# Causal attention tail: reordering the last head group's sum spreading, value products and projections, with its own PSUM bank for the final part and a two-slot reciprocal buffer

A Trainium2 kernel in raw Bass, reviewed for correctness before it was run.

## The reference

~~~python
import numpy as np
import jax
import jax.numpy as jnp
def _softmax(x, axis=-1):
    return jax.nn.softmax(x, axis=axis)
def _gelu(x):
    return jax.nn.gelu(x, approximate=True)
def _silu(x):
    return jax.nn.silu(x)
def _sigmoid(x):
    return jax.nn.sigmoid(x)
def _layernorm(x, axis=-1, eps=1e-05):
    m = jnp.mean(x, axis=axis, keepdims=True)
    v = jnp.var(x, axis=axis, keepdims=True)
    return (x - m) / jnp.sqrt(v + eps)
def _scatter_add(tgt, idx, src, axis=0):
    return tgt.at[idx].add(src)
def _segment_sum(src, seg, n):
    return jax.ops.segment_sum(src, seg, n)
kernel_name = 'mk_perceiver_d1_seqx_r4_c975f2'
def setup_inputs(seed: int=0):
    np.random.seed(seed)
    _w = jnp.asarray
    def _rec_inputs():
        import jax
        import jax.numpy as jnp
        _rk = jax.random.key(seed)
        x = -0.0003929 + 0.9999 * jax.random.normal(jax.random.fold_in(_rk, 1), (1, 256, 256), jnp.float32)
        _lenS = 256 - jax.random.randint(jax.random.fold_in(_rk, 7), (1,), 0, max(1, 256 // 4) + 1, jnp.int32)
        _lenS2 = 4096 - jax.random.randint(jax.random.fold_in(_rk, 8), (1,), 0, max(1, 4096 // 4) + 1, jnp.int32)
        _ctx_1024P = jax.random.normal(jax.random.fold_in(_rk, 11), (1, 16, 256), jnp.float32)
        _ctx_1024c = jax.random.dirichlet(jax.random.fold_in(_rk, 511), 0.3 * jnp.ones((16,), jnp.float32), (1, 4096))
        _ctx_1024t = jnp.einsum('bsk,bkd->bsd', _ctx_1024c, _ctx_1024P)
        _ctx_1024t = _ctx_1024t * jax.lax.rsqrt(jnp.mean(jnp.square(_ctx_1024t)) + 1e-12) * 0.953939
        ctx_1024 = 2.81802e-05 + 1.00001 * (_ctx_1024t + 0.3 * jax.random.normal(jax.random.fold_in(_rk, 611), (1, 4096, 256), jnp.float32))
        return (x, ctx_1024)
    x, ctx_1024 = _rec_inputs()
    def _L0_xattn_setup():
        import jax, jax.numpy as jnp
        import numpy as np
        B, SQ, SV, D = (8, 512, 512, 256)
        key = jax.random.key(seed)
        kq, kv = jax.random.split(key)
        query = jax.random.normal(kq, (B, SQ, D), dtype=jnp.float32)
        value = jax.random.normal(kv, (B, SV, D), dtype=jnp.float32)
        return {'query': query, 'value': value}
    _L0_xattn_all = _L0_xattn_setup()
    _L0_xattn_in = {k: v for k, v in _L0_xattn_all.items() if k in ()}
    del _L0_xattn_all
    def _L0_attn_setup():
        import math
        import jax, jax.numpy as jnp
        import numpy as np
        N_EMBD = 256
        N_HEAD = 16
        HEAD_DIM = N_EMBD // N_HEAD
        def alibi_slopes(n_heads):
            start = 2.0 ** (-2.0 ** (-(math.log2(n_heads) - 3)))
            return np.array([start * start ** i for i in range(n_heads)], dtype=np.float32)
        key = jax.random.key(seed)
        k1, k2, k3 = jax.random.split(key, 3)
        B, T, C = (2, 512, N_EMBD)
        x = jax.random.normal(k1, (B, T, C), dtype=jnp.float32)
        w_attn = jax.random.normal(k2, (3 * C, C), dtype=jnp.float32) * (1.0 / math.sqrt(C))
        w_proj = jax.random.normal(k3, (C, C), dtype=jnp.float32) * (1.0 / math.sqrt(C))
        return {'x': x, 'w_attn': w_attn, 'w_proj': w_proj}
    _L0_attn_all = _L0_attn_setup()
    _L0_attn_in = {k: v for k, v in _L0_attn_all.items() if k in ('w_attn', 'w_proj')}
    del _L0_attn_all
    def _L0_ffn_setup():
        import jax, jax.numpy as jnp
        import numpy as np
        B, T, C, H, E = (4, 512, 256, 512, 8)
        CAPACITY_FACTOR = 1.0
        key = jax.random.key(seed)
        ks = jax.random.split(key, 5)
        scale = 0.02
        return {'x': jax.random.normal(ks[0], (B, T, C), dtype=jnp.float32), 'Wg': jax.random.normal(ks[1], (E, C), dtype=jnp.float32) * scale, 'W1': jax.random.normal(ks[2], (E, H, C), dtype=jnp.float32) * scale, 'W2': jax.random.normal(ks[3], (E, C, H), dtype=jnp.float32) * scale, 'W3': jax.random.normal(ks[4], (E, H, C), dtype=jnp.float32) * scale}
    _L0_ffn_all = _L0_ffn_setup()
    _L0_ffn_in = {k: v for k, v in _L0_ffn_all.items() if k in ('Wg', 'W1', 'W2', 'W3')}
    del _L0_ffn_all
    return {'x': x, 'ctx_1024': ctx_1024, 'L0_attn_w_attn': _L0_attn_in['w_attn'], 'L0_attn_w_proj': _L0_attn_in['w_proj'], 'L0_ffn_Wg': _L0_ffn_in['Wg'], 'L0_ffn_W1': _L0_ffn_in['W1'], 'L0_ffn_W2': _L0_ffn_in['W2'], 'L0_ffn_W3': _L0_ffn_in['W3']}
def reference(x, ctx_1024, L0_attn_w_attn, L0_attn_w_proj, L0_ffn_Wg, L0_ffn_W1, L0_ffn_W2, L0_ffn_W3):
    import jax
    import jax.numpy as jnp
    def _L0_xattn_ref(query, value):
        import jax, jax.numpy as jnp
        import numpy as np
        B, SQ, SV, D = (8, 512, 512, 256)
        scores = jnp.einsum('bqd,bkd->bqk', query, value)
        distribution = jax.nn.softmax(scores, axis=-1)
        attention = jnp.einsum('bqk,bkd->bqd', distribution, value)
        return attention
    def _L0_attn_ref(x, w_attn, w_proj):
        import math
        import jax, jax.numpy as jnp
        import numpy as np
        N_EMBD = 256
        N_HEAD = 16
        HEAD_DIM = N_EMBD // N_HEAD
        def alibi_slopes(n_heads):
            start = 2.0 ** (-2.0 ** (-(math.log2(n_heads) - 3)))
            return np.array([start * start ** i for i in range(n_heads)], dtype=np.float32)
        B, T, C = x.shape
        H, D = (N_HEAD, HEAD_DIM)
        qkv = x @ w_attn.T
        q, k, v = jnp.split(qkv, 3, axis=-1)
        q = q.reshape(B, T, H, D).transpose(0, 2, 1, 3)
        k = k.reshape(B, T, H, D).transpose(0, 2, 1, 3)
        v = v.reshape(B, T, H, D).transpose(0, 2, 1, 3)
        att = jnp.einsum('bhqd,bhkd->bhqk', q, k) * (1.0 / math.sqrt(D))
        pos = jnp.arange(T)
        rel = pos[None, :] - pos[:, None]
        slopes = jnp.asarray(alibi_slopes(H))[:, None, None]
        causal = rel <= 0
        bias = jnp.where(causal, slopes * rel, -jnp.inf)
        att = att + bias[None]
        att = jax.nn.softmax(att, axis=-1)
        y = jnp.einsum('bhqk,bhkd->bhqd', att, v)
        y = y.transpose(0, 2, 1, 3).reshape(B, T, C)
        return y @ w_proj.T
    def _L0_ffn_ref(x, Wg, W1, W2, W3):
        import jax, jax.numpy as jnp
        import numpy as np
        B, T, C, H, E = (4, 512, 256, 512, 8)
        CAPACITY_FACTOR = 1.0
        b, t, c = x.shape
        e = Wg.shape[0]
        n = b * t
        capacity = max(1, int(CAPACITY_FACTOR * n / e))
        x_flat = x.reshape(n, c)
        scores = (x_flat @ Wg.T).T
        top_vals, token_idx = jax.lax.top_k(scores, capacity)
        token_w = jax.nn.softmax(top_vals, axis=-1)
        xg = x_flat[token_idx]
        h = jax.nn.silu(jnp.einsum('eic,ehc->eih', xg, W1)) * jnp.einsum('eic,ehc->eih', xg, W3)
        y = jnp.einsum('eih,ech->eic', h, W2) * token_w[..., None]
        out = jnp.zeros_like(x_flat).at[token_idx.reshape(-1)].add(y.reshape(-1, c))
        return out.reshape(b, t, c)
    x = x + _L0_xattn_ref(_layernorm(x, axis=-1), ctx_1024)
    x = x + _L0_attn_ref(_layernorm(x, axis=-1), L0_attn_w_attn, L0_attn_w_proj)
    x = x + _L0_ffn_ref(_layernorm(x, axis=-1), L0_ffn_Wg, L0_ffn_W1, L0_ffn_W2, L0_ffn_W3)
    return x
_drawn_inputs = setup_inputs
def setup_inputs(seed=0):
    import zlib
    import numpy as np
    out = dict(_drawn_inputs(seed))
    spreads = {}
    factors = {'L0_ffn_Wg': 8.0, 'L0_ffn_W1': 8.0, 'L0_ffn_W2': 8.0, 'L0_ffn_W3': 8.0}
    for name, (base, spread) in spreads.items():
        noise = np.random.default_rng([zlib.crc32(name.encode()), seed]).standard_normal(out[name].shape)
        drawn = base * np.exp(spread * noise) if base else spread * noise
        out[name] = jnp.asarray(drawn.astype(out[name].dtype))
    for name, factor in factors.items():
        out[name] = (out[name] * factor).astype(out[name].dtype)
    return out
~~~

## The kernel before

This version passed the check below.

Parts that the change does not touch are left out, as marked.

~~~python
from contextlib import ExitStack
import concourse.bass as bass
import concourse.mybir as mybir
FP32 = mybir.dt.float32
FP32R = mybir.dt.float32r
ALU = mybir.AluOpType
ACT = mybir.ActivationFunctionType
AX = mybir.AxisListType
P = 128
T, C, S = 256, 256, 4096
TB, KC = T // P, C // P
CH = 512
NCH = S // CH
L = NCH - 1
NT = CH // P
NH, HD = 16, 16
NG = NH // 4
HPT = P // HD
E, H, CAP = 8, 512, 32
KH = H // P
EG = E // 4
EPS = 1e-5
MASKED = -1e30
TAKEN = -3e38
SLOPES = [2.0 ** (-0.5 * (h + 1)) for h in range(NH)]
# ... lines 26 to 29 left out
NU = 3 * NG
def parts(p):
    return (p, 0, TB) if p < NG - 1 else (NG - 1, p - NG + 1, p - NG + 2)
def build(nc, x, ctx_t, ctx_v, w_qkv, w_proj, w_gate, w_up, w_down, out):
    es = ExitStack()
    with es:
        def sb(name, shape, dtype=FP32):
            return es.enter_context(nc.sbuf_tensor(name, shape, dtype))
# ... lines 38 to 41 left out
        def sem(name):
            return es.enter_context(nc.semaphore(name))
        x_sb = sb("x_sb", [P, TB, C])
        v_sb = sb("v_sb", [P, NCH, NT, C])
        wqkv_sb = sb("wqkv_sb", [P, KC, 3 * C])
        wproj_sb = sb("wproj_sb", [P, NG, C])
        wg_sb = sb("wg_sb", [P, KC, E])
        wup_sb = sb("wup_sb", [P, E, 2, KC, H])
        wdn_sb = sb("wdn_sb", [P, E, KH, C])
        kT = wdn_sb[:, :, :, :].rearrange("p e k c -> p (e k c)").rearrange("p (i k s) -> p i k s", i=NCH, k=KC)
        ident = sb("ident", [P, P])
        power = sb("power", [P, 1])
        headmask = sb("headmask", [P, HPT])
        slot_no = sb("slot_no", [P, CAP])
        ones_row = sb("ones_row", [E, T])
        stats = sb("stats", [P, TB, 6])
        meanvar = sb("meanvar", [P, TB, 2])
        vareps = sb("vareps", [P, TB])
        rstd = sb("rstd", [P, TB])
        xn = sb("xn", [P, TB, C])
        xnT = sb("xnT", [P, KC, T])
        negmax = sb("negmax", [P, TB, NCH])
        chunkneg = sb("chunkneg", [P, TB])
        shrink = sb("shrink", [P, TB, NCH])
        rowsum = sb("rowsum", [P, TB, NCH])
        denom = sb("denom", [P, TB])
        rdenom = sb("rdenom", [P, TB])
        acc = sb("acc", [P, TB, C])
        q_hi = sb("q_hi", [P, KC, T], FP32R)
        q_lo = sb("q_lo", [P, KC, T], FP32R)
        k_hi = sb("k_hi", [P, 2, KC, CH], FP32R)
        k_lo = sb("k_lo", [P, 2, KC, CH], FP32R)
        v_hi = sb("v_hi", [P, 2, NT, C], FP32R)
        v_lo = sb("v_lo", [P, 2, NT, C], FP32R)
        p_hi = sb("p_hi", [P, TB, NT, P], FP32R)
        p_lo = sb("p_lo", [P, TB, NT, P], FP32R)
        before_up = [wup_sb[:, 4:8].rearrange("p e w k h -> p (e w k h)"), 0]
        before_dn = [wdn_sb[:, 4:8].rearrange("p e k c -> p (e k c)"), 0]
        over_v = [v_sb[:, :, :, :].rearrange("p i n c -> p (i n c)"), 0]
        bias = carve(before_up, NH * 3 * P, "p (h k) -> p h k", h=NH)
        probs = before_up[0][:, before_up[1]:before_up[1] + TB * CH].rearrange("p (b k) -> p b k", b=TB)
        biased = carve(before_up, 3 * 512, "p (s k) -> p s k", s=3)
        aprobsT = carve(before_dn, 2 * 4 * 3 * P, "p (s h m q) -> p s h m q", s=2, h=4, m=3)
        y_T = carve(before_dn, NG * T, "p (g t) -> p g t", g=NG)
        kM = carve(over_v, NH * T, "p (h k) -> p h k", h=NH)
        k_plain = carve(over_v, 2 * T, "p (m t) -> p m t", m=2)
        vpad = carve(over_v, TB * NH * 32, "p (k h d) -> p k h d", k=TB, h=NH)
        aprobs = carve(over_v, 3 * 512, "p (s k) -> p s k", s=3)
        q_T = carve(over_v, 2 * T, "p (m t) -> p m t", m=2)
        nmax = sb("nmax", [P, NU, 4])
        asum = sb("asum", [P, NG, TB, 4])
        rsum = sb("rsum", [P, TB, 4])
        rwide = sb("rwide", [P, TB, 4, 32])
        r_T = sb("r_T", [P, T])
        rel = sb("rel", [P, 3 * P])
        scores = sb("scores", [E, T])
        work = sb("work", [E, T])
        top = sb("top", [E, CAP])
        negtop = sb("negtop", [E, 1])
        expd = sb("expd", [E, T])
        taken = sb("taken", [E, T])
        place = sb("place", [E, 2, T])
        wsum = sb("wsum", [E, 1])
        pw = sb("pw", [P, TB * E])
        over_v[1] = 0
        xn_hi, xn_lo = (q[:, :, :].rearrange("p k t -> p (k t)").rearrange("p (b c) -> p b c", b=TB)
                        for q in (q_hi, q_lo))
        onehot = p_hi[:, 0].rearrange("p n q -> p (n q)").rearrange("p (b n) -> p b n", b=TB)
        weighted = carve(over_v, TB * E * CAP, "p (b n) -> p b n", b=TB)
        scatter = carve(over_v, EG * TB * P, "p (g b t) -> p g b t", g=EG, b=TB)
        xg_T = carve(over_v, KC * E * CAP, "p (k n) -> p k n", k=KC)
        act = carve(over_v, EG * H, "p (g h) -> p g h", g=EG)
        h_T = carve(over_v, EG * KH * P, "p (g k n) -> p g k n", g=EG, k=KH)
        y_e = carve(over_v, EG * C, "p (g c) -> p g c", g=EG)
        x_out = carve(over_v, TB * C, "p (b c) -> p b c", b=TB)
        banks = [es.enter_context(nc.psum_tensor(f"bank{i}", [P, 512], FP32)) for i in range(8)]
        s_bank, t_bank, o_bank = banks[0:2], banks[4:6], banks[6:8]
        ln_ps = [banks[2 + b][:, 0:C].rearrange("p (k t) -> p k t", k=KC) for b in range(TB)]
        k_ps, q_ps = ([banks[i][:, 0:C].rearrange("p (m t) -> p m t", m=2) for i in pair] for pair in ((1, 6), (0, 5)))
        v_ps = [banks[i][:, 0:C] for i in (4, 7)]
        as_bank = [banks[0], banks[1], banks[6]]
        at_bank = [banks[7], banks[2]]
        y_ps = banks[4][:, 0:T]
        r_ps = banks[4][:, T:2 * T]
        proj_ps = [banks[3][:, 0:C], banks[5][:, 0:C]]
        router_ps = banks[0][0:E, 0:T]
        place_ps = [banks[1][:, 0:TB * E], banks[4][:, 0:TB * E]]
        xg_ps = [banks[3][:, 0:E * CAP], banks[2][:, 0:E * CAP]]
        scatter_ps = banks[0][:, :].rearrange("p (g b t) -> p g b t", g=EG, b=TB)
        up_ps = [[banks[4], banks[5]], [banks[6], banks[7]]]
        hT_ps = [banks[1], banks[0]]
        down_ps = [banks[2][:, 0:C], banks[3][:, 0:C]]
        moe_ps = [banks[4][:, 0:C], banks[5][:, 0:C]]
        x_loaded = sem("x_loaded")
        first_kT_loaded = sem("first_kT_loaded")
        first_v_loaded = sem("first_v_loaded")
        kT_loaded = sem("kT_loaded")
        v_loaded = sem("v_loaded")
        wqkv_loaded = sem("wqkv_loaded")
        wproj_loaded = sem("wproj_loaded")
        wg_loaded = sem("wg_loaded")
        wup_loaded = [sem(f"wup_loaded{g}") for g in range(EG)]
        wdn_loaded = [sem(f"wdn_loaded{g}") for g in range(EG)]
        out_stored = sem("out_stored")
        const_step = sem("const_step")
        ident_ready = sem("ident_ready")
        power_ready = sem("power_ready")
        consts_ready = sem("consts_ready")
        dve_step = sem("dve_step")
        vareps_ready = sem("vareps_ready")
        rstd_ready = sem("rstd_ready")
        xn_ready = sem("xn_ready")
        xnT_in_psum = sem("xnT_in_psum")
        xnT_ready = sem("xnT_ready")
        scores_ready = sem("scores_ready")
        chunkmax_ready = sem("chunkmax_ready")
        negmax_ready = sem("negmax_ready")
        probs_ready = sem("probs_ready")
        shrink_ready = sem("shrink_ready")
        probsT_in_psum = sem("probsT_in_psum")
        q_hi_ready = sem("q_hi_ready")
        q_lo_ready = sem("q_lo_ready")
        k_hi_ready = sem("k_hi_ready")
        first_k_lo_ready = sem("first_k_lo_ready")
        k_lo_ready = sem("k_lo_ready")
        v_hi_ready = sem("v_hi_ready")
        v_lo_ready = sem("v_lo_ready")
# ... lines 169 to 179 left out
        vzero_ready = sem("vzero_ready")
        kM_ready = [sem(f"kM_ready{g}") for g in range(NG)]
        rwide_ready = sem("rwide_ready")
        ascores_ready = sem("ascores_ready")
# ... lines 184 to 188 left out
        y_in_psum = sem("y_in_psum")
        y_T_ready = sem("y_T_ready")
        proj_ready = sem("proj_ready")
        router_in_psum = sem("router_in_psum")
# ... lines 193 to 220 left out
        def _(sync):
# ... lines 222 to 236 left out
            sync.dma_start(wdn_sb[:, 0:4], w_down[:, 0:4]).then_inc(wdn_loaded[0], 16)
            sync.wait_ge(aprobs_ready, NU)
            sync.dma_start(wup_sb[:, 4:8], w_up[:, 4:8]).then_inc(wup_loaded[1], 16)
            sync.wait_ge(proj_ready, TB)
# ... lines 241 to 246 left out
        def _(pool):
# ... lines 248 to 297 left out
            pool.wait_ge(v_lo_ready, NCH)
            nc.gpsimd.memset(vpad[:, :, :, HD:2 * HD], 0.0).then_inc(vzero_ready, 1)
            for b in range(TB):
                rstd_of(1, b)
            pool.wait_ge(k_plain_ready, TB)
            pool.wait_ge(consts_ready, 3)
            for g in (1, 3):
                for h in range(4 * g, 4 * g + 4):
                    nc.gpsimd.tensor_scalar(kM[:, h], k_plain[:, h // HPT], headmask[:, h % HPT:h % HPT + 1], None,
                                            ALU.mult).then_inc(kM_ready[g], 1)
            for b in range(TB):
                rstd_of(2, b)
# ... lines 310 to 313 left out
            nc.gpsimd.tensor_tensor(weighted[:, :, :].rearrange("p b (e j) -> p (b e) j", j=CAP),
                                    onehot.rearrange("p b (e j) -> p (b e) j", j=CAP).bitcast(FP32),
                                    pw[:, :].unsqueeze(2).to_broadcast([P, TB * E, CAP]),
                                    ALU.mult).then_inc(weighted_ready, 1)
        @block.vector
        def _(dve):
            steps = [0]
            def step(ins):
                steps[0] += 1
                ins.then_inc(dve_step, 1)
                dve.wait_ge(dve_step, steps[0])
            def norm_stats(b):
                step(nc.vector.bn_stats(stats[:, b], x_sb[:, b]))
                step(nc.vector.bn_aggr(meanvar[:, b], stats[:, b]))
                nc.vector.tensor_scalar(vareps[:, b:b + 1], meanvar[:, b, 1:2], EPS, None,
                                        ALU.add).then_inc(vareps_ready, 1)
            def norm_apply(n, b):
                dve.wait_ge(rstd_ready, TB * n + b + 1)
                nc.vector.tensor_scalar(xn[:, b], x_sb[:, b], meanvar[:, b, 0:1], rstd[:, b:b + 1], ALU.subtract,
                                        ALU.mult).then_inc(xn_ready, 1)
            dve.wait_ge(x_loaded, 16)
            for b in range(TB):
# ... lines 336 to 339 left out
            for k, ready in ((0, first_k_lo_ready), (1, k_lo_ready)):
# ... lines 341 to 343 left out
                dve.wait_ge(q_hi_ready, b + 1)
                cols = slice(b * P, (b + 1) * P)
                nc.vector.tensor_tensor(q_lo[:, :, cols], ln_ps[b], q_hi[:, :, cols].bitcast(FP32),
                                        ALU.subtract).then_inc(q_lo_ready, 1)
            def bias_heads(first, end):
                for h in range(first, end):
                    nc.vector.tensor_scalar(bias[:, h], rel[:, :], SLOPES[h], None, ALU.mult)
            dve.wait_ge(rel_ready, 2)
            bias_heads(0, NB0)
# ... lines 353 to 373 left out
            def next_out(i, b, turn=None, before=None):
# ... lines 375 to 379 left out
                nc.vector.scalar_tensor_tensor(denom[:, b:b + 1], denom[:, b:b + 1], shrink[:, b, bass.ds(i, 1)],
                                               rowsum[:, b, bass.ds(i, 1)], ALU.mult,
                                               ALU.add).then_inc(denom_ready, 1)
                dve.wait_ge(chunk_out_ready, turn + 1)
                dve.wait_ge(acc_ready, before + 1)
                nc.vector.scalar_tensor_tensor(acc[:, b], acc[:, b], shrink[:, b, bass.ds(i, 1)],
                                               o_bank[b][:, 0:C], ALU.mult, ALU.add).then_inc(acc_ready, 1)
            for b in range(TB):
                first_max(b)
# ... lines 389 to 411 left out
            def add_attention(b, turn):
                dve.wait_ge(denom_ready, turn + 1)
                step(nc.vector.reciprocal(rdenom[:, b:b + 1], denom[:, b:b + 1]))
                dve.wait_ge(acc_ready, turn + 1)
                step(nc.vector.scalar_tensor_tensor(x_sb[:, b], acc[:, b], rdenom[:, b:b + 1], x_sb[:, b], ALU.mult,
                                                    ALU.add))
            lo_of(L, 0)
            next_max(L, 1)
            next_out(L - 1, 1)
            lo_of(L, 1)
            next_out(L, 0)
            add_attention(0, 2 * L)
            norm_stats(0)
            next_out(L, 1)
            norm_apply(1, 0)
            add_attention(1, 2 * L + 1)
            norm_stats(1)
            norm_apply(1, 1)
            bias_heads(NB0, NH)
            dve.wait_ge(k_plain_ready, TB)
            dve.wait_ge(consts_ready, 3)
            def mask_k(g):
                for h in range(4 * g, 4 * g + 4):
                    nc.vector.tensor_scalar(kM[:, h], k_plain[:, h // HPT], headmask[:, h % HPT:h % HPT + 1], None,
                                            ALU.mult).then_inc(kM_ready[g], 1)
            def bias_unit(n):
                g, b, heads, keys = units(n)
                dve.wait_ge(ascores_ready, n + 1)
                if n >= 3:
                    dve.wait_ge(aprobs_ready, n - 2)
                for m, j in enumerate(heads):
                    at = (1 - b) * 2 * P
                    last = nc.vector.tensor_tensor_reduce(
                        out=biased[:, n % 3, m * keys:(m + 1) * keys], in0=as_bank[n % 3][:, m * keys:(m + 1) * keys],
                        in1=bias[:, 4 * g + j, at:at + keys], scale=-1.0, scalar=-MASKED, op0=ALU.add, op1=ALU.min,
                        accum_out=nmax[:, n, m:m + 1])
                last.then_inc(biased_ready, 1)
            def copy_q0(g):
                n = 3 * g
                dve.wait_ge(aprobsT_in_psum, n + 1)
                if g >= 2:
                    dve.wait_ge(y_in_psum, g - 1)
                nc.vector.tensor_copy(aprobsT[:, g % 2, :, 0], at_bank[n % 2][:, :].rearrange(
                    "p (h q) -> p h q", h=4)).then_inc(aprobsT_q0_ready, 1)
            def spread_sums(p):
                g, b0, b1 = parts(p)
                dve.wait_ge(aprobs_ready, 3 * g + (3 if b1 == TB else 1))
                step(nc.vector.reciprocal(rsum[:, b0:b1], asum[:, g, b0:b1]))
                if 0 < p < NG:
                    dve.wait_ge(y_in_psum, p)
                nc.vector.tensor_copy(rwide[:, b0:b1], rsum[:, b0:b1].unsqueeze(3).to_broadcast(
                    [P, b1 - b0, 4, 32])).then_inc(rwide_ready, 1)
            def normalize_y(p):
                g, b0, b1 = parts(p)
                cols = slice(b0 * P, b1 * P)
                dve.wait_ge(y_in_psum, p + 1)
                step(nc.vector.tensor_copy(r_T[:, cols], r_ps[:, cols]))
                nc.vector.tensor_tensor(y_T[:, g, cols], y_ps[:, cols], r_T[:, cols], ALU.mult).then_inc(y_T_ready, 1)
                if p < NG - 1:
                    dve.wait_ge(y_T_ready, p + 1)
            def add_projected(b):
                dve.wait_ge(proj_ready, b + 1)
                step(nc.vector.tensor_tensor(x_sb[:, b], proj_ps[b], x_sb[:, b], ALU.add))
                norm_stats(b)
            mask_k(0)
            for n in range(NU):
                bias_unit(n)
                if n == 1:
                    mask_k(2)
                if n % 3 == 2:
                    copy_q0(n // 3)
                if n >= 3 and n % 3 == 0:
                    spread_sums(n // 3 - 1)
                if n >= 5 and n % 3 == 2:
                    normalize_y(n // 3 - 1)
            spread_sums(NG - 1)
            spread_sums(NG)
            normalize_y(NG - 1)
            add_projected(0)
            normalize_y(NG)
            norm_apply(2, 0)
            add_projected(1)
            norm_apply(2, 1)
            dve.wait_ge(router_in_psum, 1)
            for r in range(CAP // 8):
                best = top[:, 8 * r:8 * r + 8]
                left = router_ps if r == 0 else work[:, :]
                step(nc.vector.max(best, left))
                if r == 0:
                    nc.vector.tensor_scalar(negtop[:, :], top[:, 0:1], -1.0, None, ALU.mult)
                step(nc.vector.match_replace(out=work[:, :], in_to_replace=best, in_values=left, imm_value=TAKEN))
                if r == 0:
                    nc.vector.tensor_copy(scores[:, :], router_ps).then_inc(scores_kept, 1)
            step(nc.vector.tensor_scalar(taken[:, :], work[:, :], TAKEN / 2, None, ALU.is_le))
            step(nc.vector.tensor_tensor_scan(place[:, 0], ones_row[:, :], taken[:, :], 0.0, ALU.mult, ALU.add))
            nc.vector.tensor_tensor(place[:, 0], place[:, 0], taken[:, :], ALU.mult).then_inc(place_ready, 1)
            dve.wait_ge(expd_ready, 1)
            nc.vector.tensor_tensor_reduce(out=expd[:, :], in0=expd[:, :], in1=taken[:, :], scale=1.0, scalar=0.0,
                                           op0=ALU.mult, op1=ALU.add, accum_out=wsum[:, :]).then_inc(wsum_ready, 1)
            dve.wait_ge(place_in_psum, 1)
            for b in range(TB):
                nc.vector.tensor_tensor(onehot[:, b].rearrange("p (e j) -> p e j", j=CAP),
                                        place_ps[0][:, b * E:(b + 1) * E].unsqueeze(2).to_broadcast([P, E, CAP]),
                                        slot_no[:, :].unsqueeze(1).to_broadcast([P, E, CAP]),
                                        ALU.is_equal).then_inc(onehot_ready, 1)
            dve.wait_ge(wsum_ready, 1)
            step(nc.vector.reciprocal(wsum[:, :], wsum[:, :]))
            nc.vector.tensor_scalar(place[:, 1], expd[:, :], wsum[:, :], None, ALU.mult).then_inc(weight_ready, 1)
            dve.wait_ge(place_in_psum, 2)
            nc.vector.tensor_copy(pw[:, :], place_ps[1]).then_inc(pw_ready, 1)
            dve.wait_ge(xg_in_psum, 2)
            nc.vector.tensor_copy(xg_T[:, 1], xg_ps[1]).then_inc(xg1_ready, 1)
            for g in range(EG):
                dve.wait_ge(silu_ready, g + 1)
                dve.wait_ge(up_in_psum, g + 1)
                nc.vector.tensor_tensor(act[:, g], up_ps[g][1][:, :], act[:, g], ALU.mult).then_inc(act_ready, 1)
            for g in range(EG):
                dve.wait_ge(down_in_psum, g + 1)
                nc.vector.tensor_copy(y_e[:, g], down_ps[g]).then_inc(y_e_ready, 1)
# ... lines 531 to 534 left out
        def _(act_eng):
# ... lines 536 to 596 left out
            for b in range(TB):
                cols = slice(b * P, (b + 1) * P)
                act_e.wait_ge(qkv_in_psum, 3 * b + 1)
                nc.scalar.activation(k_plain[:, :, cols], k_ps[b], ACT.Copy).then_inc(k_plain_ready, 1)
                if b == 0:
                    norm_T(1, 1)
                act_e.wait_ge(qkv_in_psum, 3 * b + 2)
                nc.scalar.activation(q_T[:, :, cols], q_ps[b], ACT.Copy, scale=HD ** -0.5).then_inc(q_ready, 1)
                act_e.wait_ge(qkv_in_psum, 3 * b + 3)
                nc.scalar.activation(vpad[:, b, :, 0:HD], v_ps[b].rearrange("p (h d) -> p h d", h=NH),
                                     ACT.Copy).then_inc(vpad_ready, 1)
            def exp_unit(n):
# ... lines 609 to 612 left out
                for m, j in enumerate(heads):
                    last = nc.scalar.activation(aprobs[:, n % 3, m * keys:(m + 1) * keys],
                                                biased[:, n % 3, m * keys:(m + 1) * keys], ACT.Exp,
                                                bias=nmax[:, n, m:m + 1], scale=-1.0,
                                                accum_out=asum[:, g, b, j:j + 1])
                last.then_inc(aprobs_ready, 1)
            def copy_q1(n):
# ... lines 620 to 623 left out
                nc.scalar.activation(aprobsT[:, g % 2, heads[0]:heads[0] + 2, 1:3],
                                     at_bank[n % 2][:, :].rearrange("p (h m q) -> p h m q", h=2, m=2),
                                     ACT.Copy).then_inc(aprobsT_q1_ready, 1)
            for n in range(NU + 1):
                if n < NU:
                    exp_unit(n)
                if n >= 1 and (n - 1) % 3:
                    copy_q1(n - 1)
            for b in range(TB):
# ... lines 633 to 651 left out
            copy_hidden(1)
        @block.tensor
        def _(pe):
            def norm_T(n, b):
                pe.wait_ge(xn_ready, TB * n + b + 1)
                for k in range(KC):
                    last = nc.tensor.transpose(ln_ps[b][:, k], xn[:, b, k * P:(k + 1) * P], ident[:, :])
                last.then_inc(xnT_in_psum, 1)
            def keep_warm(bank, times):
                for _ in range(times):
                    nc.tensor.matmul(bank[:, 0:P], ident[:, :], ident[:, :], start=True, stop=True)
            pe.wait_ge(ident_ready, 1)
            keep_warm(banks[7], W0)
            norm_T(0, 0)
            norm_T(0, 1)
            keep_warm(banks[7], W1)
            def scores_of(i, b, halves=False):
                pe.wait_ge(first_k_lo_ready if halves else k_lo_ready, 1 if halves else i + 1)
                cols = slice(b * P, (b + 1) * P)
                for k in range(KC):
                    if halves and k:
                        pe.wait_ge(k_lo_ready, 1)
                    nc.tensor.matmul(s_bank[b][:, :], q_hi[:, k, cols], k_hi[:, i % 2, k], start=(k == 0), stop=False)
                    nc.tensor.matmul(s_bank[b][:, :], q_hi[:, k, cols], k_lo[:, i % 2, k], start=False, stop=False)
                    last = nc.tensor.matmul(s_bank[b][:, :], q_lo[:, k, cols], k_hi[:, i % 2, k], start=False,
                                            stop=(k == KC - 1))
                last.then_inc(scores_ready, 1)
            def transpose_of(i, b, first=False):
# ... lines 680 to 682 left out
                for n in range(NT):
                    last = nc.tensor.transpose(t_bank[b][:, n * P:(n + 1) * P], probs[:, b, n * P:(n + 1) * P],
                                               ident[:, :])
                last.then_inc(probsT_in_psum, 1)
            def values_of(i, b, first=False, before=None):
# ... lines 688 to 691 left out
                for n in range(NT):
                    nc.tensor.matmul(o_bank[b][:, 0:C], p_hi[:, b, n], v_hi[:, i % 2, n], start=(n == 0), stop=False)
                    nc.tensor.matmul(o_bank[b][:, 0:C], p_hi[:, b, n], v_lo[:, i % 2, n], start=False, stop=False)
                    last = nc.tensor.matmul(o_bank[b][:, 0:C], p_lo[:, b, n], v_hi[:, i % 2, n], start=False,
                                            stop=(n == NT - 1))
                last.then_inc(chunk_out_ready, 1)
# ... lines 698 to 727 left out
            values_of(L, 0)
            keep_warm(banks[0], W4)
            values_of(L, 1)
            keep_warm(banks[0], W2)
            norm_T(1, 0)
            pe.wait_ge(wqkv_loaded, 16)
            pe.wait_ge(p_lo_ready, TB * NCH)
            for b in range(TB):
                pe.wait_ge(xnT_ready, b + 1)
                cols = slice(b * P, (b + 1) * P)
                for which, ps in ((1, k_ps), (0, q_ps)):
                    for m in range(2):
                        for k in range(KC):
                            at = which * C + m * P
                            last = nc.tensor.matmul(ps[b][:, m], wqkv_sb[:, k, at:at + P], xnT[:, k, cols],
                                                    start=(k == 0), stop=(k == KC - 1))
                    last.then_inc(qkv_in_psum, 1)
                    if b == 0 and not which:
                        norm_T(1, 1)
                for k in range(KC):
                    last = nc.tensor.matmul(v_ps[b], xnT[:, k, cols], wqkv_sb[:, k, 2 * C:3 * C],
                                            start=(k == 0), stop=(k == KC - 1))
                last.then_inc(qkv_in_psum, 1)
            def scores_unit(n):
                g, b, heads, keys = units(n)
                if n == 0:
                    pe.wait_ge(q_ready, TB)
                if n % 3 == 0:
                    pe.wait_ge(kM_ready[g], 4)
                if n >= 3:
                    pe.wait_ge(biased_ready, n - 2)
                h = 4 * g + heads[0]
                nc.tensor.matmul(as_bank[n % 3][:, :], q_T[:, h // HPT, b * P:(b + 1) * P],
                                 kM[:, h:h + len(heads), 0:keys], start=True, stop=True).then_inc(ascores_ready, 1)
            def transpose_unit(n):
                pe.wait_ge(aprobs_ready, n + 1)
                if n == 0:
                    pe.wait_ge(vpad_ready, TB)
                if n >= 2:
                    if (n - 2) % 3 == 0:
                        pe.wait_ge(aprobsT_q0_ready, (n - 2) // 3 + 1)
                    else:
                        pe.wait_ge(aprobsT_q1_ready, 2 * ((n - 2) // 3) + (n - 2) % 3)
                for m in range(4):
                    last = nc.tensor.transpose(at_bank[n % 2][:, m * P:(m + 1) * P],
                                               aprobs[:, n % 3, m * P:(m + 1) * P], ident[:, :])
                last.then_inc(aprobsT_in_psum, 1)
            def values_part(p):
                g, b0, b1 = parts(p)
                if b0 == 0:
                    pe.wait_ge(aprobsT_q0_ready, g + 1)
                if b1 == TB:
                    pe.wait_ge(aprobsT_q1_ready, 2 * g + 2)
                if p:
                    pe.wait_ge(y_T_ready, p)
                pe.wait_ge(rwide_ready, p + 1)
                for b in range(b0, b1):
                    nc.tensor.transpose(r_ps[:, b * P:(b + 1) * P], rwide[:, b].rearrange("p j d -> p (j d)"),
                                        ident[:, :])
                for j in range(4):
                    last = nc.tensor.matmul(y_ps[32 * j:32 * j + 32, b0 * P:b1 * P], vpad[:, 0, 4 * g + j],
                                            aprobsT[:, g % 2, j, b0:b1].rearrange("p m q -> p (m q)"), start=True,
                                            stop=(b1 < TB))
                if b1 == TB:
                    for j in range(4):
                        last = nc.tensor.matmul(y_ps[32 * j:32 * j + 32, P:2 * P], vpad[:, 1, 4 * g + j],
                                                aprobsT[:, g % 2, j, 2], start=False, stop=True)
                last.then_inc(y_in_psum, 1)
            def project(p):
                g, b0, b1 = parts(p)
                pe.wait_ge(y_T_ready, p + 1)
                if p == 0:
                    pe.wait_ge(wproj_loaded, 16)
                for b in range(b0, b1):
                    last = nc.tensor.matmul(proj_ps[b], y_T[:, g, b * P:(b + 1) * P], wproj_sb[:, g],
                                            start=(g == 0), stop=(g == NG - 1))
                    if g == NG - 1:
                        last.then_inc(proj_ready, 1)
            for n in range(3):
                scores_unit(n)
            for n in range(NU):
                if 3 <= n + 2 < NU:
                    scores_unit(n + 2)
                transpose_unit(n)
                if n >= 3 and n % 3 == 0:
                    values_part(n // 3 - 1)
                if n >= 5 and n % 3 == 2:
                    project(n // 3 - 1)
            values_part(NG - 1)
            project(NG - 1)
            values_part(NG)
            project(NG)
            for b in range(TB):
                norm_T(2, b)
            pe.wait_ge(wg_loaded, 16)
            for b in range(TB):
                pe.wait_ge(xnT_ready, TB + b + 1)
                cols = slice(b * P, (b + 1) * P)
                for k in range(KC):
                    last = nc.tensor.matmul(router_ps[:, cols], wg_sb[:, k], xnT[:, k, cols], start=(k == 0),
                                            stop=(k == KC - 1))
            last.then_inc(router_in_psum, 1)
            def place_T(a):
                for b in range(TB):
                    last = nc.tensor.transpose(place_ps[a][:, b * E:(b + 1) * E], place[:, a, b * P:(b + 1) * P],
                                               ident[0:E, 0:E])
                last.then_inc(place_in_psum, 1)
            keep_warm(banks[6], W3)
            pe.wait_ge(place_ready, 1)
            place_T(0)
            pe.wait_ge(xn_lo_ready, 1)
            for b in range(TB):
                pe.wait_ge(onehot_ready, b + 1)
                for k in range(KC):
                    for part in (xn_hi, xn_lo):
                        last = nc.tensor.matmul(xg_ps[k], part[:, b, k * P:(k + 1) * P], onehot[:, b],
                                                start=(b == 0 and part is xn_hi),
                                                stop=(b == TB - 1 and part is xn_lo))
                    if b == TB - 1:
                        last.then_inc(xg_in_psum, 1)
            pe.wait_ge(weight_ready, 1)
            place_T(1)
            pe.wait_ge(xg0_ready, 1)
            pe.wait_ge(xg1_ready, 1)
            pe.wait_ge(pw_ready, 1)
            def up(g, w, ready):
                for k in range(KC):
                    for j in range(4):
                        e = 4 * g + j
                        last = nc.tensor.matmul(up_ps[g][w][32 * j:32 * j + 32, :], xg_T[:, k, e * CAP:(e + 1) * CAP],
                                                wup_sb[:, e, w, k], start=(k == 0), stop=(k == KC - 1))
                last.then_inc(ready, 1)
            def hidden_T(g):
                pe.wait_ge(act_ready, g + 1)
                for k in range(KH):
                    last = nc.tensor.transpose(hT_ps[g][:, k * P:(k + 1) * P], act[:, g, k * P:(k + 1) * P],
                                               ident[:, :])
                last.then_inc(hT_in_psum, 1)
            def down(g):
                pe.wait_ge(hT_ready, g + 1)
                for k in range(KH):
                    for j in range(4):
                        last = nc.tensor.matmul(down_ps[g][32 * j:32 * j + 32, :], h_T[:, g, k, 32 * j:32 * j + 32],
                                                wdn_sb[:, 4 * g + j, k], start=(k == 0), stop=(k == KH - 1))
                last.then_inc(down_in_psum, 1)
            def back_to_tokens(g):
                pe.wait_ge(y_e_ready, g + 1)
                for b in range(TB):
                    last = nc.tensor.matmul(moe_ps[b], scatter[:, g, b], y_e[:, g], start=(g == 0),
                                            stop=(g == EG - 1))
                    if g == EG - 1:
# ... lines 879 to 885 left out
            for g in range(EG):
                for b in range(TB):
                    last = nc.tensor.transpose(scatter_ps[:, g, b], weighted[:, b, g * P:(g + 1) * P], ident[:, :])
            last.then_inc(scatter_in_psum, 1)
            hidden_T(0)
# ... lines 891 to 899 left out
def kernel(x, ctx_1024, L0_attn_w_attn, L0_attn_w_proj, L0_ffn_Wg, L0_ffn_W1, L0_ffn_W2, L0_ffn_W3):
# ... lines 901 to 906 left out
    w_proj = np.asarray(L0_attn_w_proj)
    padded = np.zeros((P, NG, C), w_proj.dtype)
    padded.reshape(4, 32, NG, C)[:, 0:HD] = w_proj.T.reshape(NG, 4, HD, C).transpose(1, 2, 0, 3)
    up = [np.asarray(w).transpose(2, 0, 1).reshape(KC, P, E, H).transpose(1, 2, 0, 3)
          for w in (L0_ffn_W1, L0_ffn_W3)]
# ... lines 912 to 923 left out
    aps = [nc.dram_tensor(k, a.shape, mybir.dt.from_np(a.dtype), kind="ExternalInput").ap()
           for k, a in arrays.items()]
    aps.append(nc.dram_tensor("x_out_dram", (P, TB, C), FP32, kind="ExternalOutput").ap())
# ... lines 927 to 930 left out
~~~

## The change

The last head group of the causal attention is handled in two parts, one per query block. The change shortens the serial tail: the reciprocal sums of the first part are spread before the previous group is normalized. The value products of both parts are issued ahead of the projections that would otherwise delay them. The final part gets bank 0, free by then, so its matmuls need not wait for the vector engine to drain bank 4. `rsum` gains a second slot so that the earlier spread does not overwrite a slot that may still be read.

~~~diff
--- before.py
+++ after.py
@@ -89,9 +89,9 @@
         aprobs = carve(over_v, 3 * 512, "p (s k) -> p s k", s=3)
         q_T = carve(over_v, 2 * T, "p (m t) -> p m t", m=2)
         nmax = sb("nmax", [P, NU, 4])
         asum = sb("asum", [P, NG, TB, 4])
-        rsum = sb("rsum", [P, TB, 4])
+        rsum = sb("rsum", [P, 2, TB, 4])
         rwide = sb("rwide", [P, TB, 4, 32])
         r_T = sb("r_T", [P, T])
         rel = sb("rel", [P, 3 * P])
         scores = sb("scores", [E, T])
@@ -120,10 +120,9 @@
         k_ps, q_ps = ([banks[i][:, 0:C].rearrange("p (m t) -> p m t", m=2) for i in pair] for pair in ((1, 6), (0, 5)))
         v_ps = [banks[i][:, 0:C] for i in (4, 7)]
         as_bank = [banks[0], banks[1], banks[6]]
         at_bank = [banks[7], banks[2]]
-        y_ps = banks[4][:, 0:T]
-        r_ps = banks[4][:, T:2 * T]
+        y_ps, r_ps = ([bank[:, at:at + T] for bank in [banks[4]] * NG + [banks[0]]] for at in (0, T))
         proj_ps = [banks[3][:, 0:C], banks[5][:, 0:C]]
         router_ps = banks[0][0:E, 0:T]
         place_ps = [banks[1][:, 0:TB * E], banks[4][:, 0:TB * E]]
         xg_ps = [banks[3][:, 0:E * CAP], banks[2][:, 0:E * CAP]]
@@ -455,19 +454,19 @@
                     "p (h q) -> p h q", h=4)).then_inc(aprobsT_q0_ready, 1)
             def spread_sums(p):
                 g, b0, b1 = parts(p)
                 dve.wait_ge(aprobs_ready, 3 * g + (3 if b1 == TB else 1))
-                step(nc.vector.reciprocal(rsum[:, b0:b1], asum[:, g, b0:b1]))
+                step(nc.vector.reciprocal(rsum[:, g % 2, b0:b1], asum[:, g, b0:b1]))
                 if 0 < p < NG:
                     dve.wait_ge(y_in_psum, p)
-                nc.vector.tensor_copy(rwide[:, b0:b1], rsum[:, b0:b1].unsqueeze(3).to_broadcast(
+                nc.vector.tensor_copy(rwide[:, b0:b1], rsum[:, g % 2, b0:b1].unsqueeze(3).to_broadcast(
                     [P, b1 - b0, 4, 32])).then_inc(rwide_ready, 1)
             def normalize_y(p):
                 g, b0, b1 = parts(p)
                 cols = slice(b0 * P, b1 * P)
                 dve.wait_ge(y_in_psum, p + 1)
-                step(nc.vector.tensor_copy(r_T[:, cols], r_ps[:, cols]))
-                nc.vector.tensor_tensor(y_T[:, g, cols], y_ps[:, cols], r_T[:, cols], ALU.mult).then_inc(y_T_ready, 1)
+                step(nc.vector.tensor_copy(r_T[:, cols], r_ps[p][:, cols]))
+                nc.vector.tensor_tensor(y_T[:, g, cols], y_ps[p][:, cols], r_T[:, cols], ALU.mult).then_inc(y_T_ready, 1)
                 if p < NG - 1:
                     dve.wait_ge(y_T_ready, p + 1)
             def add_projected(b):
                 dve.wait_ge(proj_ready, b + 1)
@@ -481,11 +480,12 @@
                 if n % 3 == 2:
                     copy_q0(n // 3)
                 if n >= 3 and n % 3 == 0:
                     spread_sums(n // 3 - 1)
+                if n == NU - 1:
+                    spread_sums(NG - 1)
                 if n >= 5 and n % 3 == 2:
                     normalize_y(n // 3 - 1)
-            spread_sums(NG - 1)
             spread_sums(NG)
             normalize_y(NG - 1)
             add_projected(0)
             normalize_y(NG)
@@ -777,21 +777,21 @@
                 if b0 == 0:
                     pe.wait_ge(aprobsT_q0_ready, g + 1)
                 if b1 == TB:
                     pe.wait_ge(aprobsT_q1_ready, 2 * g + 2)
-                if p:
+                if 0 < p < NG:
                     pe.wait_ge(y_T_ready, p)
                 pe.wait_ge(rwide_ready, p + 1)
                 for b in range(b0, b1):
-                    nc.tensor.transpose(r_ps[:, b * P:(b + 1) * P], rwide[:, b].rearrange("p j d -> p (j d)"),
+                    nc.tensor.transpose(r_ps[p][:, b * P:(b + 1) * P], rwide[:, b].rearrange("p j d -> p (j d)"),
                                         ident[:, :])
                 for j in range(4):
-                    last = nc.tensor.matmul(y_ps[32 * j:32 * j + 32, b0 * P:b1 * P], vpad[:, 0, 4 * g + j],
+                    last = nc.tensor.matmul(y_ps[p][32 * j:32 * j + 32, b0 * P:b1 * P], vpad[:, 0, 4 * g + j],
                                             aprobsT[:, g % 2, j, b0:b1].rearrange("p m q -> p (m q)"), start=True,
                                             stop=(b1 < TB))
                 if b1 == TB:
                     for j in range(4):
-                        last = nc.tensor.matmul(y_ps[32 * j:32 * j + 32, P:2 * P], vpad[:, 1, 4 * g + j],
+                        last = nc.tensor.matmul(y_ps[p][32 * j:32 * j + 32, P:2 * P], vpad[:, 1, 4 * g + j],
                                                 aprobsT[:, g % 2, j, 2], start=False, stop=True)
                 last.then_inc(y_in_psum, 1)
             def project(p):
                 g, b0, b1 = parts(p)
@@ -810,13 +810,14 @@
                     scores_unit(n + 2)
                 transpose_unit(n)
                 if n >= 3 and n % 3 == 0:
                     values_part(n // 3 - 1)
-                if n >= 5 and n % 3 == 2:
+                if n >= 5 and n % 3 == 2 and n < NU - 1:
                     project(n // 3 - 1)
             values_part(NG - 1)
+            project(NG - 2)
+            values_part(NG)
             project(NG - 1)
-            values_part(NG)
             project(NG)
             for b in range(TB):
                 norm_T(2, b)
             pe.wait_ge(wg_loaded, 16)
~~~

## The check

The check is the build for the chip, then a run in the instruction-level simulator with its race detector on. The run must end, and the outputs must be finite and agree with the reference within bounds. The ways it can end:

A. it passes
B. a data race: two accesses to the same memory (SBUF, PSUM or DRAM) that nothing orders, a PSUM bank conflict among them
C. a semaphore race: a wait that different increments can meet, or an increment or clear that is not ordered with a wait and can change what the wait sees
D. deadlock or hang: instructions wait on each other for ever, whether the build finds the cycle, the simulator stops, or the run times out
E. NaN or inf turns up in an output or on the way
F. wrong values: finite, but they differ from the reference by more than the check allows
G. a read of memory that was never written or still holds another tile's data, or an access out of bounds
H. the build refuses the kernel: no space, an operand or instruction that the hardware rules do not allow, or a check of the builder such as low-precision accumulation
I. the chip stops the program with an error

## The review, before the run

With `NG = 4` and `NU = 12`, the parts are p = 0, 1, 2 (whole groups), p = 3 (group 3, block 0) and p = 4 (group 3, block 1). The `y_ps` and `r_ps` lists have five entries: bank 4 for p = 0 to 3 and bank 0 for p = 4.

**Bank 0, the place that deserves the least trust.**
- It is also `as_bank[0]`, last written by `scores_unit(9)` and last read by `bias_unit(9)`.
- PE passes `transpose_unit(9)` only at `aprobs_ready >= 10`. The exponential of unit 9 consumes the output of `bias_unit(9)`; its own wait is in left-out lines.
- Independently, `values_part(4)` waits `rwide_ready >= 5`, and DVE raises that long after `bias_unit(9)`.
- The next writer is the router matmul. PE first runs `project(4)`, which waits `y_T_ready >= 5`. That increment is on the last instruction of `normalize_y(4)`, whose `r_ps[4]` read was already closed by `step`. Both reads of bank 0 are finished.

**Bank 4.**
- `values_part(3)` still waits `y_T_ready >= 3`, so `normalize_y(2)` has drained it.
- The relaxed guard `if 0 < p < NG` drops only the wait of p = 4, which no longer writes bank 4.
- While DVE reads bank 4 in `normalize_y(3)`, PE writes bank 0. It then stops in `project(3)` at `y_T_ready >= 4`. No bank is shared.

**Written bits.**
- For p = 4 the transpose fills `r_ps[4][:, 128:256]`.
- Four matmuls with `start=True` open columns 128:256, one per quadrant, and four with `start=False` add to them.
- The Trainium skill's PSUM page says a first matmul clears bits over its bank and quadrants, not data. The transposed sums therefore survive.
- DVE reads only columns 128:256 of each half, all written.
- The projection groups in banks 3 and 5 stay open over g = 0 to 3, and nothing else writes those banks meanwhile.

**`rwide`.**
- `spread_sums(3)` overwrites block 0 after `y_in_psum >= 3`, when `values_part(2)` has read both blocks.
- `spread_sums(4)` has no such wait of its own. It follows on the same engine and writes block 1, which `values_part(3)` does not read.

**`rsum`.**
- `spread_sums(3)` now runs its reciprocal before any wait that proves the copy of `spread_sums(2)` finished. That copy reads slot 0 and the reciprocal writes slot 1.
- Slot 1 was last read by `spread_sums(1)`. `normalize_y(1)` waited `y_in_psum >= 2`, which needs `rwide_ready >= 2`.
- Parts 3 and 4 share slot 1 in disjoint blocks.
- The shape after `g % 2` is still `[P, b, 4]`, so `unsqueeze(3)` is right. The cost is 32 more bytes per partition, with the SBUF total near 202 KiB.

**Deadlock trace.**
- DVE runs `copy_q0(3)`, `spread_sums(3)`, `normalize_y(2)`, `spread_sums(4)`, `normalize_y(3)`, `add_projected(0)`, `normalize_y(4)`.
- PE runs `values_part(3)`, `project(2)`, `values_part(4)`, `project(3)`, `project(4)`.
- `spread_sums(3)` needs `aprobs_ready >= 10` and `y_in_psum >= 3`; PE produced the latter at n = 9.
- `values_part(3)` needs `rwide_ready >= 4` and `y_T_ready >= 3`, both from earlier DVE work.
- `values_part(4)` needs `rwide_ready >= 5` and `aprobsT_q1_ready >= 8`; neither depends on later PE work.
- `add_projected(0)` needs `project(3)`, which needs only `normalize_y(3)`. There is no cycle.

**Counts.**
- `rwide_ready`, `y_in_psum` and `y_T_ready` each reach 5, each raised by one engine in part order.
- `project` runs for p = 0, 1 in the loop and 2, 3, 4 after it, because `n < NU - 1` skips n = 11. `proj_ready` reaches 2.

**Other reuse.**
- `r_T` is safe. `normalize_y(2)` ends on `y_T_ready >= 3`, and parts 3 and 4 use separate columns.
- `aprobsT` and `y_T` are reloaded by the `wdn_sb[:, 4:8]` transfer only after `proj_ready >= 2`, which follows every PE read of them.
- Numerics are unchanged: same operands, same accumulation order.

Chances: A 93%, B 3%, C 0.5%, D 1%, E 0.3%, F 1%, G 0.5%, H 0.5%, I 0.2%.

Forecast: A.

## The result

The version passed the check.

## An earlier try

An earlier version of this change failed with a data race:

~~~text
RaceCondition: Single-core race (core 0)
WRITE(rsum) without proper synchronization with prior op READ(rsum) which is DVE instruction #195, but this WRITE is only synchronized with DVE instructions through #194.
Prior Instruction I-545 : DVE TensorCopy wait:S[y_in_psum]>=2 out=[dt.float32@rwide_set:[[256, 128], [1, 256]]] in=[dt.float32@rsum_set:[[8, 128], [1, 8], [0, 32]]]  update:S[rwide_ready]++1
Current Instruction I-558 : DVE Reciprocal wait:S[aprobs_ready]>=10 out=[dt.float32@rsum_set:[[8, 128], [1, 4]]] in=[dt.float32@asum_set+24:[[32, 128], [1, 4]]]  update:S[dve_step]++1
~~~

From that version to this one:

~~~diff
--- before.py
+++ after.py
@@ -84,19 +84,19 @@
         aprobsT = carve(before_dn, 2 * 4 * 3 * P, "p (s h m q) -> p s h m q", s=2, h=4, m=3)
         y_T = carve(before_dn, NG * T, "p (g t) -> p g t", g=NG)
         kM = carve(over_v, NH * T, "p (h k) -> p h k", h=NH)
         k_plain = carve(over_v, 2 * T, "p (m t) -> p m t", m=2)
         vpad = carve(over_v, TB * NH * 32, "p (k h d) -> p k h d", k=TB, h=NH)
         aprobs = carve(over_v, 3 * 512, "p (s k) -> p s k", s=3)
         q_T = carve(over_v, 2 * T, "p (m t) -> p m t", m=2)
         nmax = sb("nmax", [P, NU, 4])
         asum = sb("asum", [P, NG, TB, 4])
-        rsum = sb("rsum", [P, TB, 4])
+        rsum = sb("rsum", [P, 2, TB, 4])
         rwide = sb("rwide", [P, TB, 4, 32])
         r_T = sb("r_T", [P, T])
         rel = sb("rel", [P, 3 * P])
         scores = sb("scores", [E, T])
         work = sb("work", [E, T])
         top = sb("top", [E, CAP])
         negtop = sb("negtop", [E, 1])
         expd = sb("expd", [E, T])
         taken = sb("taken", [E, T])
@@ -449,22 +449,22 @@
                 n = 3 * g
                 dve.wait_ge(aprobsT_in_psum, n + 1)
                 if g >= 2:
                     dve.wait_ge(y_in_psum, g - 1)
                 nc.vector.tensor_copy(aprobsT[:, g % 2, :, 0], at_bank[n % 2][:, :].rearrange(
                     "p (h q) -> p h q", h=4)).then_inc(aprobsT_q0_ready, 1)
             def spread_sums(p):
                 g, b0, b1 = parts(p)
                 dve.wait_ge(aprobs_ready, 3 * g + (3 if b1 == TB else 1))
-                step(nc.vector.reciprocal(rsum[:, b0:b1], asum[:, g, b0:b1]))
+                step(nc.vector.reciprocal(rsum[:, g % 2, b0:b1], asum[:, g, b0:b1]))
                 if 0 < p < NG:
                     dve.wait_ge(y_in_psum, p)
-                nc.vector.tensor_copy(rwide[:, b0:b1], rsum[:, b0:b1].unsqueeze(3).to_broadcast(
+                nc.vector.tensor_copy(rwide[:, b0:b1], rsum[:, g % 2, b0:b1].unsqueeze(3).to_broadcast(
                     [P, b1 - b0, 4, 32])).then_inc(rwide_ready, 1)
             def normalize_y(p):
                 g, b0, b1 = parts(p)
                 cols = slice(b0 * P, b1 * P)
                 dve.wait_ge(y_in_psum, p + 1)
                 step(nc.vector.tensor_copy(r_T[:, cols], r_ps[p][:, cols]))
                 nc.vector.tensor_tensor(y_T[:, g, cols], y_ps[p][:, cols], r_T[:, cols], ALU.mult).then_inc(y_T_ready, 1)
                 if p < NG - 1:
                     dve.wait_ge(y_T_ready, p + 1)
~~~

## Which parts matter

Each of these was run through the same check:

- the change without its part at lines 93 to 93 (from `rsum = sb("rsum", [P, TB, 4])`) of the kernel before: was refused by the build ("AssertionError: reciprocal free size mismatch: AP[0] has 2 elements per partition, AP[1] has 8 elements per partition /   line 928, in kernel: build(nc, *aps) /   line 317, in build: @block.vector")
- the change without its part at lines 124 to 462 (from `y_ps = banks[4][:, 0:T]`) of the kernel before: was refused by the build ("AssertionError: reciprocal free size mismatch: AP[0] has 16 elements per partition, AP[1] has 8 elements per partition /   line 929, in kernel: build(nc, *aps) /   line 318, in build: @block.vector")

## Why

**`rsum` is the decided place.**
- On DVE, `spread_sums(2)` runs at n = 9 and `spread_sums(3)` at n = 11, now ahead of `normalize_y(2)`.
- In the earlier order, `normalize_y(2)` waited `y_in_psum >= 3`. That needs `values_part(2)`, and so `rwide_ready >= 3`, the increment on the `spread_sums(2)` copy. That wait proved the copy had finished reading `rsum`.
- Moving `spread_sums(NG - 1)` ahead lost that proof for its reciprocal, which stands before `dve.wait_ge(y_in_psum, p)`.

Nothing between the two supplies another proof.
- `bias_unit(10)` and `bias_unit(11)` wait on `ascores_ready >= 11` and `>= 12`. PE issues those scores at n = 8 and, at n = 9, ahead of `values_part(2)`. Their other waits, `aprobs_ready >= 8` and `>= 9`, concern units 7 and 8.
- `copy_q0(3)` waits `aprobsT_in_psum >= 10`, which `transpose_unit(9)` raises, also ahead of `values_part(2)`. Its other wait is only `y_in_psum >= 2`.
- `aprobs_ready >= 10` concerns unit 9, whose `bias_unit(9)` precedes `spread_sums(2)` on DVE.

The earlier try confirms this. With one `rsum`, the detector named a reciprocal waiting `S[aprobs_ready]>=10` against a TensorCopy waiting `S[y_in_psum]>=2`. Those waits fit only p = 3 and p = 2. The engine's issue order did not count as ordering.

**Why two slots close it.**
- Group 2 uses slot 0 and group 3 uses slot 1.
- Slot 1 was last read by the `spread_sums(1)` copy. `normalize_y(1)`, at n = 8, waited `y_in_psum >= 2`, and `values_part(1)` needs `rwide_ready >= 2`. The copy is therefore finished.
- Slot 0 is rewritten by `spread_sums(2)` after `normalize_y(0)` waited `y_in_psum >= 1`, which covers the group 0 copy.
- Parts 3 and 4 share slot 1 but use blocks 0 and 1. The declaration and indexing are the only differences from the failing try, so they decide the outcome.

**`rwide`.** The `spread_sums(3)` copy keeps its `y_in_psum >= 3`, after `values_part(2)` has read both blocks. `spread_sums(4)` writes block 1, while `values_part(3)` reads block 0.

**Banks 4 and 0.**
- `values_part(3)` still waits `y_T_ready >= 3` before writing bank 4.
- The change drops that wait for p = 4 alone, through `if 0 < p < NG` (p = 0 had none before either), and p = 4 has bank 0. Skipping the wait with bank 4 kept would let PE write a bank that `normalize_y(3)` reads (not run).
- Bank 0's earlier reader, `bias_unit(9)`, precedes `spread_sums(4)` on DVE, and `values_part(4)` waits `rwide_ready >= 5`. Another proof is that the `biased` data that reader produced has to pass through the exponential, whose own wait is in left-out lines, before `aprobs_ready` reaches 10, which `transpose_unit(9)` waits for.
- Its later writer, the router matmul, follows `project(4)`, which waits `y_T_ready >= 5`.

**Order.** PE issues `values_part(3)`, `project(2)`, `values_part(4)`, `project(3)`, `project(4)`. DVE issues `spread_sums(4)` before `normalize_y(3)`, so no semaphore that `values_part(4)` waits on needs `project(3)` or `project(4)`; on PE it still stands behind `project(2)`. `n < NU - 1` drops only n = 11 from the loop, and `project(NG - 2)` replaces it.

**What the evidence does not settle.** Both runs with a part left out were refused for a shape mismatch: 2 against 8 elements, and 16 against 8. They show only that the `rsum` declaration and its use must change together. They say nothing about whether the second bank, the relaxed wait or the new PE order is needed. No timing is shown.

## On a chip

The simulator pass leaves open whether the bank 0 and bank 4 hand-overs hold under real timing; the Trainium skill's PSUM page says two engines in one bank and quadrant at once raise an error and can return wrong data. Whether the `rsum` overlap of the earlier try would corrupt a value on a chip, and whether the reordering saves time, rests on nothing shown.

## The review in hindsight

The forecast was right, and the deciding step was sound: the review said that `spread_sums(3)` "now runs its reciprocal before any wait that proves the copy of `spread_sums(2)` finished", then that the copy reads slot 0 and the reciprocal writes slot 1. That is the pair of instructions the detector named in the earlier try, so the slot was correctly seen as load-bearing. The proof for slot 1, through `normalize_y(1)` and `rwide_ready >= 2`, also holds.

The ranking was weaker. Bank 0 was called the place that deserves the least trust and `rsum` came fifth, although `rsum` is where the one recorded race of this change occurred. The statement that no wait proves the copy finished was also asserted without counting out `bias_unit(10)`, `bias_unit(11)` and `copy_q0(3)`.

## What to carry to other kernels

When a step is moved earlier on an engine, list the waits it used to follow and find which buffer reuse each of them was covering; here moving a step ahead of `normalize_y(2)` uncovered a write after a read on one engine, and the detector did not accept issue order as ordering. Check the first write of the moved step, not only the one behind its own wait. A second slot has to be checked in its turn: look for a wait already passed that proves the previous reader of that slot finished. Change the declaration and every index together; here the build refused the shapes when either changed alone.
